# A change to a kernel

A Trainium2 kernel in Tile for eight cores. Each change is traced through the code before it is run; then its result is given, and at the end why.

## The inputs

From the reference program:

~~~python
kernel_name = 'mk_flamingo_gated_d1_seqx_r8_ebb956'
~~~

The reference program's inputs, by name, type and shape, before any split over the cores:

~~~text
x: bfloat16 [32, 100, 128]
ctx_1024: bfloat16 [32, 1444, 128]
g_xattn: bfloat16 [1]
g_ffn: bfloat16 [1]
L0_xattn_Wq: bfloat16 [128, 128]
L0_xattn_Wk: bfloat16 [128, 128]
L0_xattn_Wv: bfloat16 [128, 128]
L0_xattn_Wo: bfloat16 [128, 128]
L0_xattn_bo: bfloat16 [128]
L0_ffn_router_w: bfloat16 [8, 128]
L0_ffn_w1: bfloat16 [8, 128, 256]
L0_ffn_w2: bfloat16 [8, 256, 128]
~~~

## The kernel

This version passes the check below.

~~~python
import numpy as np
from concourse import bass, mybir
F32 = mybir.dt.float32
BF = mybir.dt.bfloat16
ALU = mybir.AluOpType
ACT = mybir.ActivationFunctionType
ENG = mybir.EngineType
CORES = ("core_a", "core_b", "hbm")
NB, T, D, E = 4, 100, 128, 8
NK = 448
def input_shard_spec():
    return {"x": (CORES, None, None), "ctx_1024": (CORES, None, None)}
def kernel(tc, ins, outs):
    nc = tc.nc
    x, ctx, out = ins["x"], ins["ctx_1024"], outs[0]
    SCALE = float(1.0 / np.sqrt(np.float32(8)))
    uid = [0]
    with (
        tc.sbuf_pool(name="sb", bufs=1) as sb,
        tc.psum_pool(name="ps", bufs=1) as ps,
        tc.manual_schedule(engines={ENG.PE, ENG.Activation, ENG.DVE, ENG.Pool, ENG.SP}),
    ):
        def bank(k, shape, dt=F32, nb=1):
            uid[0] += 1
            n = int(np.prod(shape[1:]))
            t = ps.tile(
                [128, nb * (512 if dt == F32 else 1024)], dt, offset=2048 * k, name=f"b{k}_{uid[0]}"
            )
            v = t[0 : shape[0], 0:n]
            if len(shape) == 3:
                v = v.rearrange("p (a b) -> p a b", a=shape[1])
            elif len(shape) == 4:
                v = v.rearrange("p (a b c) -> p a b c", a=shape[1], b=shape[2])
            return v
        def S(shape, dt, nm):
            return sb.tile(shape, dt, name=nm)
        xt = S([T, 2, 2, D], BF, "xt")
        nc.sync.dma_start(
            out=xt[:].rearrange("p h j d -> p h (j d)"),
            in_=x.rearrange("b t d -> (b t d)").rearrange("(h p f) -> p h f", h=2, p=T),
        )
        ct = S([T, NB, D], BF, "ct")
        nc.scalar.dma_start(out=ct[:], in_=ctx[:, 0:T, :].rearrange("b t d -> t b d"))
        wa = {n: S([D, D], BF, "wa" + n) for n in ["Wk", "Wq", "Wv", "Wo"]}
        nc.sync.dma_start(out=wa["Wk"][:], in_=ins["L0_xattn_Wk"][:, :])
        nc.sync.dma_start(out=wa["Wq"][:], in_=ins["L0_xattn_Wq"][:, :])
        nc.scalar.dma_start(out=wa["Wv"][:], in_=ins["L0_xattn_Wv"][:, :])
        nc.sync.dma_start(out=wa["Wo"][:], in_=ins["L0_xattn_Wo"][:, :])
        gs = S([T, 2], BF, "gs")
        nc.sync.dma_start(out=gs[:, 0:1], in_=ins["g_xattn"][:].partition_broadcast(T))
        nc.sync.dma_start(out=gs[:, 1:2], in_=ins["g_ffn"][:].partition_broadcast(T))
        bo = S([T, D], BF, "bo")
        nc.sync.dma_start(out=bo[:], in_=ins["L0_xattn_bo"][:].partition_broadcast(T))
        rw = S([E, D], BF, "rw")
        nc.sync.dma_start(out=rw[:], in_=ins["L0_ffn_router_w"][:, :])
        w1s = S([D, E, 256], BF, "w1s")
        nc.sync.dma_start(out=w1s[:], in_=ins["L0_ffn_w1"].rearrange("e d f -> d e f"))
        w2s = S([128, E, 2, D], BF, "w2s")
        nc.sync.dma_start(
            out=w2s[:].rearrange("p e c d -> p e (c d)"),
            in_=ins["L0_ffn_w2"].rearrange("e (p c) d -> p e (c d)", c=2),
        )
        scr = S([1, 2], F32, "scr")
        nc.vector.memset(scr[:], 0.0)
        nc.scalar.activation(scr[:, 1:2], scr[:, 0:1], ACT.Exp)
        identb = S([128, 128], BF, "identb")
        nc.gpsimd.memset(identb[:], 1.0)
        nc.gpsimd.affine_select(
            identb[:], identb[:], pattern=[[-1, 128]], compare_op=ALU.is_equal, fill=0.0, base=0, channel_multiplier=1
        )
        tri = S([128, 64], BF, "tri")
        nc.vector.memset(tri[:], 1.0)
        for hh in range(2):
            tv = tri[64 * hh : 64 * hh + 64, :]
            nc.gpsimd.affine_select(
                tv, tv, pattern=[[1, 64]], compare_op=ALU.is_ge, fill=0.0, base=0, channel_multiplier=-1
            )
        hm3 = S([128, 4, 4], F32, "hm3")
        nc.vector.memset(hm3[:], 1.0)
        nc.gpsimd.affine_select(
            hm3[:], hm3[:], pattern=[[-32, 4], [-8, 4]], compare_op=ALU.is_ge, fill=0.0, base=0, channel_multiplier=1
        )
        nc.gpsimd.affine_select(
            hm3[:], hm3[:], pattern=[[32, 4], [8, 4]], compare_op=ALU.is_ge, fill=0.0, base=7, channel_multiplier=-1
        )
        mhalf = S([T, 1], F32, "mhalf")
        nc.vector.memset(mhalf[:], -0.5)
        identf = S([128, 128], F32, "identf")
        nc.vector.tensor_copy(identf[:], identb[:])
        hm = S([128, 4], F32, "hm")
        nc.vector.tensor_reduce(
            hm[:], hm3[:].rearrange("p g j -> p j g"), axis=mybir.AxisListType.X, op=ALU.max
        )
        ctT = S([D, NK], BF, "ctT")
        nc.vector.memset(ctT[:, 400:NK], 0.0)
        vx = S([128, 4, 16, 9], BF, "vx")
        nc.vector.memset(vx[:, :, :, 8:9], 1.0)
        pA = [[S([128, 828], BF, f"pA{h}{g}") for g in range(2)] for h in range(2)]
        pB = [[S([128, 288], BF, f"pB{h}{g}") for g in range(2)] for h in range(2)]
        for h in range(2):
            for g in range(2):
                nc.vector.memset(pA[h][g][:, 800:828], 0.0)
        hTs = [S([128, 2, 428], BF, f"hT{i}") for i in range(3)]
        for i in range(3):
            nc.vector.memset(hTs[i][:, :, 400:428], 0.0)
        def ln_stats(src, nm):
            st = S([T, 2, 6], F32, nm + "st")
            mv = S([T, 2, 2], F32, nm + "mv")
            ve = S([T, 2], F32, nm + "ve")
            rs = S([T, 2], F32, nm + "rs")
            for j in range(2):
                nc.vector.bn_stats(st[:, j, :], src[:, j, :])
            for j in range(2):
                nc.vector.bn_aggr(mv[:, j, :], st[:, j, :])
            nc.vector.tensor_scalar(ve[:], mv[:, :, 1], 1e-5, None, ALU.add)
            nc.gpsimd.tensor_tensor(rs[:], ve[:], mhalf[:].to_broadcast([T, 2]), ALU.pow)
            return mv, rs
        def ln_apply(dst, src, mv, rs):
            for j in range(2):
                nc.vector.tensor_scalar(
                    dst[:, j, :], src[:, j, :], mv[:, j, 0:1], rs[:, j : j + 1], ALU.subtract, ALU.mult
                )
        ln1 = [ln_stats(xt[:, h, :, :], f"l1{h}") for h in range(2)]
        pst = bank(0, [128, 4, T], BF)
        for b in range(NB):
            nc.tensor.transpose(pst[:, b, :], ct[:, b, :], identb[0:T, 0:T])
        nc.scalar.copy(ctT[:, 0:400].rearrange("p (b t) -> p b t", b=4), pst)
        pswk = bank(1, [128, D], BF)
        nc.tensor.transpose(pswk, wa["Wk"][:], identb[:])
        WkT = S([128, D], BF, "WkT")
        nc.scalar.copy(WkT[:], pswk)
        psw = bank(2, [128, 3, D], BF)
        for i, n in enumerate(["Wq", "Wv", "Wo"]):
            nc.tensor.transpose(psw[:, i, :], wa[n][:], identb[:])
        wT = S([128, 3, D], BF, "wT")
        nc.scalar.copy(wT[:], psw)
        WqT, WvT, WoT = (wT[:, i, :] for i in range(3))
        psk = bank(3, [128, NK])
        nc.tensor.matmul(psk, WkT[:], ctT[:], start=True, stop=True)
        kT = S([128, NK], BF, "kT")
        nc.scalar.copy(kT[:], psk)
        psv = bank(0, [128, 2, 2, D])
        for hf in range(2):
            for ab in range(2):
                for bi in range(2):
                    k0 = (2 * hf + bi) * T + 64 * ab
                    nc.tensor.matmul(
                        psv[64 * bi : 64 * bi + 64, hf, ab, :], ctT[:, k0 : k0 + 64], WvT, start=True, stop=True
                    )
        qx = S([128, NB, 4, T], BF, "qx")
        xn = [S([T, 2, D], BF, f"xn{h}") for h in range(2)]
        def query(h):
            ln_apply(xn[h], xt[:, h, :, :], *ln1[h])
            px = bank(6, [128, 2, T], BF)
            for j in range(2):
                nc.tensor.transpose(px[:, j, :], xn[h][:, j, :], identb[0:T, 0:T])
            xnT = S([128, 2 * T], BF, f"xnT{h}")
            nc.vector.tensor_copy(xnT[:].rearrange("p (t j) -> p j t", j=2), px)
            psq = bank(7, [128, 2, T])
            nc.tensor.matmul(psq.rearrange("p b t -> p (b t)"), WqT, xnT[:], start=True, stop=True)
            for j in range(4):
                o = qx[:, 2 * h : 2 * h + 2, j, :]
                if j % 2 == 0:
                    nc.vector.tensor_scalar(o, psq, hm[:, j : j + 1], None, ALU.mult)
                else:
                    nc.scalar.mul(o, psq, hm[:, j : j + 1])
        def scores(h, gp, which):
            k = 2 * gp if which == 0 else 4
            uid[0] += 1
            s = ps.tile([128, 2, 512], F32, offset=2048 * k, name=f"s{uid[0]}")
            for gi in range(2):
                g = 2 * gp + gi
                r = slice(32 * g, 32 * g + 32)
                for bi in range(2):
                    b = 2 * h + bi
                    o = slice(64 * bi, 64 * bi + 64)
                    if which == 0:
                        nc.tensor.matmul(
                            s[o, gi, 0:400], kT[r, b * T : b * T + 64],
                            qx[r, b, :, :].rearrange("p j t -> p (j t)"), start=True, stop=True,
                        )
                    else:
                        nc.tensor.matmul(
                            s[o, gi, 0:144], kT[r, b * T + 64 : b * T + 128], qx[r, b, :, 64:T],
                            start=True, stop=True,
                        )
            return s
        def expo(h, gp, which, s):
            n = 400 if which == 0 else 144
            p = (pA if which == 0 else pB)[h][gp]
            nc.scalar.activation(
                p[:, 0 : 2 * n].rearrange("p (g f) -> p g f", g=2), s[:, :, 0:n], ACT.Exp, scale=SCALE
            )
        def mask(h, gp, which):
            m = 64 if which == 0 else 36
            p = (pA if which == 0 else pB)[h][gp]
            n = 800 if which == 0 else 288
            v = p[:, 0:n].rearrange("p (g t) -> p g t", g=8)[:, :, 0:m]
            nc.vector.tensor_tensor(v, v, tri[:, 0:m].unsqueeze(1).to_broadcast([128, 8, m]), ALU.mult)
        def pv(h, gp, y):
            pyf = y
            for ab in range(2):
                for hh in range(8):
                    hd = gp * 8 + hh
                    for bi in range(2):
                        if ab == 0:
                            rr = slice(64 * bi, 64 * bi + 64)
                            nc.tensor.matmul(
                                pyf[:, bi, 9 * hd : 9 * hd + 9],
                                pA[h][gp][rr, hh * T : hh * T + 128],
                                vx[rr, 2 * h, hd, :],
                                start=(hd == 0), stop=False,
                            )
                        else:
                            rr = slice(64 * bi, 64 * bi + 36)
                            nc.tensor.matmul(
                                pyf[64:T, bi, 9 * hd : 9 * hd + 9],
                                pB[h][gp][rr, hh * 36 : hh * 36 + 36],
                                vx[rr, 2 * h + 1, hd, :],
                                start=False, stop=False,
                            )
            if gp == 1:
                for bi in range(2):
                    rr = slice(64 * bi, 64 * bi + 64)
                    nc.tensor.matmul(
                        pyf[:, bi, 144:153], pA[h][0][rr, 0:128], vx[rr, 2 * h, 0, :], start=False, stop=True
                    )
        rD = [S([T, 2, 16], F32, f"rD{h}") for h in range(2)]
        yn = [S([T, 2, D], BF, f"yn{h}") for h in range(2)]
        yT = [S([128, T, 2], BF, f"yT{h}") for h in range(2)]
        x1 = [S([T, 2, D], F32, f"x1{h}") for h in range(2)]
        x2 = [S([T, 2, D], F32, f"x2{h}") for h in range(2)]
        x2T = [S([128, 2, T], BF, f"x2T{h}") for h in range(2)]
        x2F = [S([128, 2, T], F32, f"x2F{h}") for h in range(2)]
        def norm_y(h, pyf):
            v = pyf[0:T, :, 0:144].rearrange("p b (h n) -> p b h n", n=9)
            nc.vector.reciprocal(rD[h][:], v[:, :, :, 8])
            nc.vector.tensor_tensor(
                yn[h][:].rearrange("p b (n d) -> p b n d", d=8), v[:, :, :, 0:8],
                rD[h][:].unsqueeze(3).to_broadcast([T, 2, 16, 8]), ALU.mult,
            )
        def y_T(h, copy):
            p = bank(6, [128, 2, T], BF)
            for bi in range(2):
                nc.tensor.transpose(p[:, bi, :], yn[h][:, bi, :], identb[0:T, 0:T])
            copy(yT[h][:].rearrange("p t j -> p (t j)"), p.rearrange("p b t -> p (b t)"))
        def wo(h):
            p = bank(7, [T, 2, D])
            for j in range(2):
                nc.tensor.matmul(p[:, j, :], yT[h][:, :, j], WoT, start=True, stop=True)
            return p
        def resid(h, p):
            nc.vector.scalar_tensor_tensor(x1[h][:], p, tg[:, 0:1], xb[:, h, :, :], ALU.mult, ALU.add)
        def x2_T(h):
            p = bank(6, [128, 2, T])
            for j in range(2):
                nc.tensor.transpose(p[:, j, :], x2[h][:, j, :], identf[0:T, 0:T])
            nc.scalar.copy(x2T[h][:], p)
            nc.scalar.copy(x2F[h][:], p)
        wg = [S([T, 2, E], F32, f"wg{h}") for h in range(2)]
        def logits(h):
            lg = bank(7, [T, 2, E])
            for j in range(2):
                nc.tensor.matmul(lg[:, j, :], x2F[h][:, j, :], rwT[:], start=True, stop=True)
            return lg
        def router(h, lg):
            ls = S([T, 2, E], F32, f"ls{h}")
            nc.vector.tensor_copy(ls[:], lg)
            m8 = S([T, 2, 8], F32, f"m8{h}")
            for j in range(2):
                nc.vector.max(m8[:, j, :], ls[:, j, :])
            dl = S([T, 2], F32, f"dl{h}")
            nc.vector.tensor_tensor(dl[:], m8[:, :, 0], m8[:, :, 1], ALU.subtract)
            th = S([T, 2], F32, f"th{h}")
            nc.scalar.activation(th[:], dl[:], ACT.Tanh, scale=0.5)
            w = wg[h]
            s = S([T, 2, E], F32, f"s{h}")
            bc = lambda ap: ap.to_broadcast([T, 2, E])
            nc.vector.tensor_tensor(w[:], ls[:], bc(m8[:, :, 0:1]), ALU.is_equal)
            nc.vector.tensor_tensor(s[:], ls[:], bc(m8[:, :, 1:2]), ALU.is_ge)
            tw = S([T, 2], F32, f"tw{h}")
            t2 = S([T, 2], F32, f"t2{h}")
            nc.vector.tensor_scalar(tw[:], th[:], tg[:, 1:2], None, ALU.mult)
            nc.vector.tensor_scalar(t2[:], th[:], nhg[:], phg[:], ALU.mult, ALU.add)
            nc.vector.tensor_tensor(w[:], w[:], bc(tw[:].unsqueeze(2)), ALU.mult)
            nc.vector.tensor_tensor(w[:], w[:], bc(t2[:].unsqueeze(2)), ALU.add)
            nc.vector.tensor_tensor(w[:], w[:], s[:], ALU.mult)
        def mm1(h, ep):
            uid[0] += 1
            p = ps.tile([128, 2, 512], F32, offset=2048 * 2 * (ep % 2), name=f"pH{uid[0]}")
            for ei in range(2):
                for c in range(2):
                    nc.tensor.matmul(
                        p[:, ei, c * 200 : c * 200 + 200],
                        w1s[:, 2 * ep + ei, :].rearrange("p (f c) -> p c f", c=2)[:, c, :],
                        x2T[h][:].rearrange("p j t -> p (j t)"),
                        start=True, stop=True,
                    )
            return p
        def gelu(u, p):
            nc.scalar.activation(hTs[u % 3][:, :, 0:400], p[:, :, 0:400], ACT.Gelu)
        def mm2(u, ep):
            p = bank(4 + u % 2, [128, 2, 2, D])
            for ei in range(2):
                for j in range(2):
                    for c in range(2):
                        o = c * 200 + j * T
                        nc.tensor.matmul(
                            p[:, ei, j, :], hTs[u % 3][:, ei, o : o + 128], w2s[:, 2 * ep + ei, c, :],
                            start=(c == 0), stop=(c == 1),
                        )
            return p
        acc = [S([T, 2, D], F32, f"acc{h}") for h in range(2)]
        ob = [S([T, 256], BF, f"ob{h}") for h in range(2)]
        def comb(h, ep, p):
            for ei in range(2):
                e = 2 * ep + ei
                for j in range(2):
                    src = x1[h] if e == 0 else acc[h]
                    dst = ob[h][:, j * D : j * D + D] if e == E - 1 else acc[h][:, j, :]
                    nc.vector.scalar_tensor_tensor(
                        dst, p[0:T, ei, j, :], wg[h][:, j, e : e + 1], src[:, j, :], ALU.mult, ALU.add
                    )
        every = S([T, 2, 8, 256], BF, "every")
        def send(h):
            ev = every[:, h, :, :]
            with tc.collective(replica_groups=[list(range(8))], shared_outs=[ev], sems=1) as cc:
                (recv,) = cc.sems
                inc = cc.remote_dma_broadcast_einops(ev, ob[h][:], remote_sem=recv, repeat="R p f -> S p R f")
                cc.wait_inc(recv, inc, acquire=[ev])
            dst = out.rearrange("b t d -> (b t d)").rearrange("(r h p f) -> h p r f", r=8, h=2, p=T)
            nc.sync.dma_start(out=dst[h], in_=ev)
        query(0)
        nc.scalar.copy(vx[:, :, :, 0:8], psv.rearrange("p h a (n d) -> p (h a) n d", d=8))
        a00 = scores(0, 0, 0)
        b00 = scores(0, 0, 1)
        expo(0, 0, 0, a00)
        query(1)
        a01 = scores(0, 1, 0)
        expo(0, 0, 1, b00)
        b01 = scores(0, 1, 1)
        mask(0, 0, 0)
        mask(0, 0, 1)
        expo(0, 1, 0, a01)
        expo(0, 1, 1, b01)
        a10 = scores(1, 0, 0)
        b10 = scores(1, 0, 1)
        y0 = ps.tile([128, 2, 512], F32, offset=2048 * 6, name="y0")
        pv(0, 0, y0)
        a11 = scores(1, 1, 0)
        expo(1, 0, 0, a10)
        mask(0, 1, 0)
        mask(0, 1, 1)
        pv(0, 1, y0)
        expo(1, 0, 1, b10)
        b11 = scores(1, 1, 1)
        norm_y(0, y0)
        mask(1, 0, 0)
        mask(1, 0, 1)
        expo(1, 1, 0, a11)
        y_T(0, nc.vector.tensor_copy)
        expo(1, 1, 1, b11)
        tg = S([T, 2], F32, "tg")
        nc.scalar.activation(tg[:], gs[:], ACT.Tanh)
        nc.scalar.activation(scr[:, 1:2], scr[:, 0:1], ACT.Gelu)
        xb = S([T, 2, 2, D], F32, "xb")
        nc.vector.scalar_tensor_tensor(
            xb[:].rearrange("p h j d -> p (h j) d"),
            bo[:].unsqueeze(1).to_broadcast([T, 4, D]), tg[:, 0:1],
            xt[:].rearrange("p h j d -> p (h j) d"), ALU.mult, ALU.add,
        )
        nhg = S([T, 1], F32, "nhg")
        phg = S([T, 1], F32, "phg")
        nc.vector.tensor_scalar(nhg[:], tg[:, 1:2], -0.5, None, ALU.mult)
        nc.vector.tensor_scalar(phg[:], tg[:, 1:2], 0.5, None, ALU.mult)
        o0 = wo(0)
        resid(0, o0)
        y1 = ps.tile([128, 2, 512], F32, offset=2048 * 4, name="y1")
        mask(1, 1, 0)
        mask(1, 1, 1)
        l20 = ln_stats(x1[0], "l20")
        pv(1, 0, y1)
        pv(1, 1, y1)
        norm_y(1, y1)
        psr = bank(7, [128, E], BF)
        nc.tensor.transpose(psr, rw[:], identb[0:E, 0:E])
        rwT = S([D, E], F32, "rwT")
        nc.scalar.copy(rwT[:], psr)
        y_T(1, nc.scalar.copy)
        ln_apply(x2[0], x1[0], *l20)
        o1 = wo(1)
        resid(1, o1)
        x2_T(0)
        l21 = ln_stats(x1[1], "l21")
        units = [(h, ep) for h in range(2) for ep in range(4)]
        pH = {0: mm1(*units[0])}
        lg0 = logits(0)
        pH[1] = mm1(*units[1])
        router(0, lg0)
        ln_apply(x2[1], x1[1], *l21)
        gelu(0, pH[0])
        x2_T(1)
        pW = {}
        for u in range(8):
            if u + 1 < 8:
                gelu(u + 1, pH[u + 1])
            pW[u] = mm2(u, units[u][1])
            if u + 2 < 8:
                pH[u + 2] = mm1(*units[u + 2])
            comb(*units[u], pW[u])
            if u == 0:
                lg1 = logits(1)
                router(1, lg1)
            if u == 3:
                send(0)
        send(1)
~~~

## The check

Each version is built for the chip and then run in the instruction-level simulator with its race detector on. The run must end, and the outputs must be finite and agree with the reference within bounds. A version can fail by a data race, a semaphore race, a deadlock, NaN or inf, wrong values, a read of memory that it has not written, or a refusal by the build. The simulator fills memory that was never written with NaN and refuses most reads of bytes that still belong to an earlier tile. Tile gives a tile its slot at its first write; tiles of one tag take their slots in the order in which the code first writes them, while other ready work may be reordered; a deadlock over slots is found when the kernel is built.

## Change 1, to the kernel above

~~~diff
--- before.py
+++ after.py
@@ -39,13 +39,15 @@
             out=xt[:].rearrange("p h j d -> p h (j d)"),
             in_=x.rearrange("b t d -> (b t d)").rearrange("(h p f) -> p h f", h=2, p=T),
         )
-        ct = S([T, NB, D], BF, "ct")
-        nc.scalar.dma_start(out=ct[:], in_=ctx[:, 0:T, :].rearrange("b t d -> t b d"))
+        ct = S([T, 4, D], BF, "ct")
+        nc.scalar.dma_start(
+            out=ct[:].rearrange("q r d -> q (r d)"),
+            in_=ctx[:, 0:T, :].rearrange("b (p r) d -> b p (r d)", r=4),
+        )
         wa = {n: S([D, D], BF, "wa" + n) for n in ["Wk", "Wq", "Wv", "Wo"]}
         nc.sync.dma_start(out=wa["Wk"][:], in_=ins["L0_xattn_Wk"][:, :])
         nc.sync.dma_start(out=wa["Wq"][:], in_=ins["L0_xattn_Wq"][:, :])
         nc.scalar.dma_start(out=wa["Wv"][:], in_=ins["L0_xattn_Wv"][:, :])
-        nc.sync.dma_start(out=wa["Wo"][:], in_=ins["L0_xattn_Wo"][:, :])
         gs = S([T, 2], BF, "gs")
         nc.sync.dma_start(out=gs[:, 0:1], in_=ins["g_xattn"][:].partition_broadcast(T))
         nc.sync.dma_start(out=gs[:, 1:2], in_=ins["g_ffn"][:].partition_broadcast(T))
@@ -53,6 +55,7 @@
         nc.sync.dma_start(out=bo[:], in_=ins["L0_xattn_bo"][:].partition_broadcast(T))
         rw = S([E, D], BF, "rw")
         nc.sync.dma_start(out=rw[:], in_=ins["L0_ffn_router_w"][:, :])
+        nc.sync.dma_start(out=wa["Wo"][:], in_=ins["L0_xattn_Wo"][:, :])
         w1s = S([D, E, 256], BF, "w1s")
         nc.sync.dma_start(out=w1s[:], in_=ins["L0_ffn_w1"].rearrange("e d f -> d e f"))
         w2s = S([128, E, 2, D], BF, "w2s")
@@ -74,6 +77,13 @@
             tv = tri[64 * hh : 64 * hh + 64, :]
             nc.gpsimd.affine_select(
                 tv, tv, pattern=[[1, 64]], compare_op=ALU.is_ge, fill=0.0, base=0, channel_multiplier=-1
+            )
+        ntri = S([128, 36], BF, "ntri")
+        nc.vector.memset(ntri[:], 0.0)
+        for hh in range(2):
+            tv = ntri[64 * hh : 64 * hh + 64, :]
+            nc.gpsimd.affine_select(
+                tv, tv, pattern=[[1, 36]], compare_op=ALU.is_ge, fill=-1e30, base=0, channel_multiplier=-1
             )
         hm3 = S([128, 4, 4], F32, "hm3")
         nc.vector.memset(hm3[:], 1.0)
@@ -122,24 +132,42 @@
                 )
         ln1 = [ln_stats(xt[:, h, :, :], f"l1{h}") for h in range(2)]
         pst = bank(0, [128, 4, T], BF)
-        for b in range(NB):
-            nc.tensor.transpose(pst[:, b, :], ct[:, b, :], identb[0:T, 0:T])
-        nc.scalar.copy(ctT[:, 0:400].rearrange("p (b t) -> p b t", b=4), pst)
-        pswk = bank(1, [128, D], BF)
-        nc.tensor.transpose(pswk, wa["Wk"][:], identb[:])
-        WkT = S([128, D], BF, "WkT")
-        nc.scalar.copy(WkT[:], pswk)
-        psw = bank(2, [128, 3, D], BF)
-        for i, n in enumerate(["Wq", "Wv", "Wo"]):
-            nc.tensor.transpose(psw[:, i, :], wa[n][:], identb[:])
-        wT = S([128, 3, D], BF, "wT")
-        nc.scalar.copy(wT[:], psw)
-        WqT, WvT, WoT = (wT[:, i, :] for i in range(3))
-        psk = bank(3, [128, NK])
-        nc.tensor.matmul(psk, WkT[:], ctT[:], start=True, stop=True)
+        for r in range(4):
+            nc.tensor.transpose(pst[:, r, :], ct[:, r, :], identb[0:T, 0:T])
+        nc.scalar.copy(
+            ctT[:, 0:400].rearrange("p (b q r) -> p r b q", b=4, r=4), pst.rearrange("p r (b q) -> p r b q", b=4)
+        )
+        def wtrans(n, k, eng):
+            p = bank(k, [128, D], BF)
+            nc.tensor.transpose(p, wa[n][:], identb[:])
+            w = S([128, D], BF, n + "T")
+            eng(w[:], p)
+            return w[:]
+        WkT = wtrans("Wk", 1, nc.scalar.copy)
+        WqT = wtrans("Wq", 2, nc.scalar.copy)
+        psk = bank(4, [128, NK])
+        nc.tensor.matmul(psk, WkT, ctT[:], start=True, stop=True)
         kT = S([128, NK], BF, "kT")
         nc.scalar.copy(kT[:], psk)
-        psv = bank(0, [128, 2, 2, D])
+        WvT = wtrans("Wv", 3, nc.scalar.copy)
+        qx = [S([128, 2, 4, T], BF, f"qx{h}") for h in range(2)]
+        xn = [S([T, 2, D], BF, f"xn{h}") for h in range(2)]
+        def query_T(h, copy):
+            px = bank(6, [128, 2, T], BF)
+            for j in range(2):
+                nc.tensor.transpose(px[:, j, :], xn[h][:, j, :], identb[0:T, 0:T])
+            xnT = S([128, 2 * T], BF, f"xnT{h}")
+            copy(xnT[:].rearrange("p (t j) -> p j t", j=2), px)
+            return xnT
+        def q_mm(xnT, k):
+            psq = bank(k, [128, 2, T])
+            nc.tensor.matmul(psq.rearrange("p b t -> p (b t)"), WqT, xnT[:], start=True, stop=True)
+            return psq
+        ln_apply(xn[0], xt[:, 0, :, :], *ln1[0])
+        xnT0 = query_T(0, nc.vector.tensor_copy)
+        q0a = q_mm(xnT0, 7)
+        q0b = q_mm(xnT0, 2)
+        psv = bank(5, [128, 2, 2, D])
         for hf in range(2):
             for ab in range(2):
                 for bi in range(2):
@@ -147,42 +175,41 @@
                     nc.tensor.matmul(
                         psv[64 * bi : 64 * bi + 64, hf, ab, :], ctT[:, k0 : k0 + 64], WvT, start=True, stop=True
                     )
-        qx = S([128, NB, 4, T], BF, "qx")
-        xn = [S([T, 2, D], BF, f"xn{h}") for h in range(2)]
-        def query(h):
-            ln_apply(xn[h], xt[:, h, :, :], *ln1[h])
-            px = bank(6, [128, 2, T], BF)
-            for j in range(2):
-                nc.tensor.transpose(px[:, j, :], xn[h][:, j, :], identb[0:T, 0:T])
-            xnT = S([128, 2 * T], BF, f"xnT{h}")
-            nc.vector.tensor_copy(xnT[:].rearrange("p (t j) -> p j t", j=2), px)
-            psq = bank(7, [128, 2, T])
-            nc.tensor.matmul(psq.rearrange("p b t -> p (b t)"), WqT, xnT[:], start=True, stop=True)
-            for j in range(4):
-                o = qx[:, 2 * h : 2 * h + 2, j, :]
-                if j % 2 == 0:
-                    nc.vector.tensor_scalar(o, psq, hm[:, j : j + 1], None, ALU.mult)
-                else:
-                    nc.scalar.mul(o, psq, hm[:, j : j + 1])
-        def scores(h, gp, which):
-            k = 2 * gp if which == 0 else 4
+        for i in range(2):
+            nc.vector.tensor_scalar(qx[0][:, :, i, :], q0a, hm[:, i : i + 1], None, ALU.mult)
+        for i in range(2, 4):
+            nc.scalar.mul(qx[0][:, :, i, :], q0b, hm[:, i : i + 1])
+        tg = S([T, 2], F32, "tg")
+        nc.scalar.activation(tg[:], gs[:], ACT.Tanh)
+        nc.scalar.copy(vx[:, :, :, 0:8], psv.rearrange("p h a (n d) -> p (h a) n d", d=8))
+        def stile(k):
             uid[0] += 1
-            s = ps.tile([128, 2, 512], F32, offset=2048 * k, name=f"s{uid[0]}")
+            return ps.tile([128, 2, 512], F32, offset=2048 * k, name=f"s{uid[0]}")
+        def scores(h, gp, which, k):
+            s = stile(k)
+            for gi in range(2):
+                g = 2 * gp + gi
+                r = slice(32 * g, 32 * g + 32)
+                if which == 1:
+                    nc.tensor.matmul(
+                        s[:, gi, 0:144].rearrange("p (j t) -> p j t", j=4), identb[:],
+                        ntri[:].unsqueeze(1).to_broadcast([128, 4, 36]), start=True, stop=False,
+                    )
             for gi in range(2):
                 g = 2 * gp + gi
                 r = slice(32 * g, 32 * g + 32)
                 for bi in range(2):
-                    b = 2 * h + bi
+                    k0 = (2 * h + bi) * T
                     o = slice(64 * bi, 64 * bi + 64)
                     if which == 0:
                         nc.tensor.matmul(
-                            s[o, gi, 0:400], kT[r, b * T : b * T + 64],
-                            qx[r, b, :, :].rearrange("p j t -> p (j t)"), start=True, stop=True,
+                            s[o, gi, 0:400], kT[r, k0 : k0 + 64],
+                            qx[h][r, bi, :, :].rearrange("p j t -> p (j t)"), start=True, stop=True,
                         )
                     else:
                         nc.tensor.matmul(
-                            s[o, gi, 0:144], kT[r, b * T + 64 : b * T + 128], qx[r, b, :, 64:T],
-                            start=True, stop=True,
+                            s[o, gi, 0:144], kT[r, k0 + 64 : k0 + 128], qx[h][r, bi, :, 64:T],
+                            start=False, stop=True,
                         )
             return s
         def expo(h, gp, which, s):
@@ -191,103 +218,99 @@
             nc.scalar.activation(
                 p[:, 0 : 2 * n].rearrange("p (g f) -> p g f", g=2), s[:, :, 0:n], ACT.Exp, scale=SCALE
             )
-        def mask(h, gp, which):
-            m = 64 if which == 0 else 36
-            p = (pA if which == 0 else pB)[h][gp]
-            n = 800 if which == 0 else 288
-            v = p[:, 0:n].rearrange("p (g t) -> p g t", g=8)[:, :, 0:m]
-            nc.vector.tensor_tensor(v, v, tri[:, 0:m].unsqueeze(1).to_broadcast([128, 8, m]), ALU.mult)
-        def pv(h, gp, y):
-            pyf = y
-            for ab in range(2):
-                for hh in range(8):
-                    hd = gp * 8 + hh
-                    for bi in range(2):
-                        if ab == 0:
-                            rr = slice(64 * bi, 64 * bi + 64)
-                            nc.tensor.matmul(
-                                pyf[:, bi, 9 * hd : 9 * hd + 9],
-                                pA[h][gp][rr, hh * T : hh * T + 128],
-                                vx[rr, 2 * h, hd, :],
-                                start=(hd == 0), stop=False,
-                            )
-                        else:
-                            rr = slice(64 * bi, 64 * bi + 36)
-                            nc.tensor.matmul(
-                                pyf[64:T, bi, 9 * hd : 9 * hd + 9],
-                                pB[h][gp][rr, hh * 36 : hh * 36 + 36],
-                                vx[rr, 2 * h + 1, hd, :],
-                                start=False, stop=False,
-                            )
-            if gp == 1:
+        def mask(h, gp):
+            v = pA[h][gp][:, 0:800].rearrange("p (g t) -> p g t", g=8)[:, :, 0:64]
+            nc.vector.tensor_tensor(v, v, tri[:].unsqueeze(1).to_broadcast([128, 8, 64]), ALU.mult)
+        def pv(h, gp, ab, y):
+            for hh in range(8):
+                hd = gp * 8 + hh
                 for bi in range(2):
-                    rr = slice(64 * bi, 64 * bi + 64)
-                    nc.tensor.matmul(
-                        pyf[:, bi, 144:153], pA[h][0][rr, 0:128], vx[rr, 2 * h, 0, :], start=False, stop=True
-                    )
-        rD = [S([T, 2, 16], F32, f"rD{h}") for h in range(2)]
+                    if ab == 0:
+                        rr = slice(64 * bi, 64 * bi + 64)
+                        nc.tensor.matmul(
+                            y[:, bi, 9 * hd : 9 * hd + 9], pA[h][gp][rr, hh * T : hh * T + 128],
+                            vx[rr, 2 * h, hd, :], start=(hd == 0), stop=False,
+                        )
+                    else:
+                        rr = slice(64 * bi, 64 * bi + 36)
+                        nc.tensor.matmul(
+                            y[64:T, bi, 9 * hd : 9 * hd + 9], pB[h][gp][rr, hh * 36 : hh * 36 + 36],
+                            vx[rr, 2 * h + 1, hd, :], start=False, stop=False,
+                        )
+        def pv_close(h, y):
+            for bi in range(2):
+                rr = slice(64 * bi, 64 * bi + 64)
+                nc.tensor.matmul(
+                    y[:, bi, 144:153], pA[h][0][rr, 0:128], vx[rr, 2 * h, 0, :], start=False, stop=True
+                )
+        rD = S([T, 2, 2, 16], F32, "rD")
         yn = [S([T, 2, D], BF, f"yn{h}") for h in range(2)]
         yT = [S([128, T, 2], BF, f"yT{h}") for h in range(2)]
         x1 = [S([T, 2, D], F32, f"x1{h}") for h in range(2)]
-        x2 = [S([T, 2, D], F32, f"x2{h}") for h in range(2)]
+        x2 = [S([T, 2, D], BF, f"x2{h}") for h in range(2)]
         x2T = [S([128, 2, T], BF, f"x2T{h}") for h in range(2)]
-        x2F = [S([128, 2, T], F32, f"x2F{h}") for h in range(2)]
+        x1F = [S([128, 2, T], F32, f"x1F{h}") for h in range(2)]
         def norm_y(h, pyf):
             v = pyf[0:T, :, 0:144].rearrange("p b (h n) -> p b h n", n=9)
-            nc.vector.reciprocal(rD[h][:], v[:, :, :, 8])
+            nc.vector.reciprocal(rD[:, h, :, :], v[:, :, :, 8])
             nc.vector.tensor_tensor(
                 yn[h][:].rearrange("p b (n d) -> p b n d", d=8), v[:, :, :, 0:8],
-                rD[h][:].unsqueeze(3).to_broadcast([T, 2, 16, 8]), ALU.mult,
-            )
-        def y_T(h, copy):
-            p = bank(6, [128, 2, T], BF)
+                rD[:, h, :, :].unsqueeze(3).to_broadcast([T, 2, 16, 8]), ALU.mult,
+            )
+        def y_T(h, k, copy):
+            p = bank(k, [128, 2, T], BF)
             for bi in range(2):
                 nc.tensor.transpose(p[:, bi, :], yn[h][:, bi, :], identb[0:T, 0:T])
             copy(yT[h][:].rearrange("p t j -> p (t j)"), p.rearrange("p b t -> p (b t)"))
-        def wo(h):
-            p = bank(7, [T, 2, D])
+        def wo(h, k):
+            p = bank(k, [T, 2, D])
             for j in range(2):
                 nc.tensor.matmul(p[:, j, :], yT[h][:, :, j], WoT, start=True, stop=True)
             return p
         def resid(h, p):
             nc.vector.scalar_tensor_tensor(x1[h][:], p, tg[:, 0:1], xb[:, h, :, :], ALU.mult, ALU.add)
-        def x2_T(h):
-            p = bank(6, [128, 2, T])
-            for j in range(2):
-                nc.tensor.transpose(p[:, j, :], x2[h][:, j, :], identf[0:T, 0:T])
-            nc.scalar.copy(x2T[h][:], p)
-            nc.scalar.copy(x2F[h][:], p)
+        def x1_T(h, k, copy):
+            p = bank(k, [128, 2, T])
+            for j in range(2):
+                nc.tensor.transpose(p[:, j, :], x1[h][:, j, :], identf[0:T, 0:T])
+            copy(x1F[h][:], p)
+        def x2_T(h, k, copy):
+            p = bank(k, [128, 2, T], BF)
+            for j in range(2):
+                nc.tensor.transpose(p[:, j, :], x2[h][:, j, :], identb[0:T, 0:T])
+            copy(x2T[h][:], p)
         wg = [S([T, 2, E], F32, f"wg{h}") for h in range(2)]
-        def logits(h):
-            lg = bank(7, [T, 2, E])
-            for j in range(2):
-                nc.tensor.matmul(lg[:, j, :], x2F[h][:, j, :], rwT[:], start=True, stop=True)
+        rt = [dict(
+            ls=S([T, 2, E], F32, f"ls{h}"), m8=S([T, 2, 8], F32, f"m8{h}"), dl=S([T, 2], F32, f"dl{h}"),
+            th=S([T, 2], F32, f"th{h}"), s=S([T, 2, E], F32, f"s{h}"), q=S([T, 2, E], F32, f"q{h}"),
+        ) for h in range(2)]
+        bc = lambda ap: ap.to_broadcast([T, 2, E])
+        def logits(h, k):
+            lg = bank(k, [T, 2, E])
+            for j in range(2):
+                nc.tensor.matmul(lg[:, j, :], x1F[h][:, j, :], rwT[:], start=True, stop=True)
             return lg
-        def router(h, lg):
-            ls = S([T, 2, E], F32, f"ls{h}")
-            nc.vector.tensor_copy(ls[:], lg)
-            m8 = S([T, 2, 8], F32, f"m8{h}")
-            for j in range(2):
-                nc.vector.max(m8[:, j, :], ls[:, j, :])
-            dl = S([T, 2], F32, f"dl{h}")
-            nc.vector.tensor_tensor(dl[:], m8[:, :, 0], m8[:, :, 1], ALU.subtract)
-            th = S([T, 2], F32, f"th{h}")
-            nc.scalar.activation(th[:], dl[:], ACT.Tanh, scale=0.5)
-            w = wg[h]
-            s = S([T, 2, E], F32, f"s{h}")
-            bc = lambda ap: ap.to_broadcast([T, 2, E])
-            nc.vector.tensor_tensor(w[:], ls[:], bc(m8[:, :, 0:1]), ALU.is_equal)
-            nc.vector.tensor_tensor(s[:], ls[:], bc(m8[:, :, 1:2]), ALU.is_ge)
-            tw = S([T, 2], F32, f"tw{h}")
-            t2 = S([T, 2], F32, f"t2{h}")
-            nc.vector.tensor_scalar(tw[:], th[:], tg[:, 1:2], None, ALU.mult)
-            nc.vector.tensor_scalar(t2[:], th[:], nhg[:], phg[:], ALU.mult, ALU.add)
-            nc.vector.tensor_tensor(w[:], w[:], bc(tw[:].unsqueeze(2)), ALU.mult)
-            nc.vector.tensor_tensor(w[:], w[:], bc(t2[:].unsqueeze(2)), ALU.add)
-            nc.vector.tensor_tensor(w[:], w[:], s[:], ALU.mult)
+        def router_a(h, lg, rs):
+            r = rt[h]
+            nc.vector.tensor_tensor(r["ls"][:], lg, bc(rs[:].unsqueeze(2)), ALU.mult)
+            for j in range(2):
+                nc.vector.max(r["m8"][:, j, :], r["ls"][:, j, :])
+            nc.vector.tensor_tensor(r["dl"][:], r["m8"][:, :, 0], r["m8"][:, :, 1], ALU.subtract)
+            nc.vector.tensor_tensor(r["q"][:], r["ls"][:], bc(r["m8"][:, :, 0:1]), ALU.is_equal)
+            nc.vector.tensor_tensor(r["s"][:], r["ls"][:], bc(r["m8"][:, :, 1:2]), ALU.is_ge)
+        def router_b(h):
+            r = rt[h]
+            nc.scalar.activation(r["th"][:], r["dl"][:], ACT.Tanh, scale=0.5)
+            nc.vector.tensor_scalar(r["s"][:], r["s"][:], phg[:], None, ALU.mult)
+            nc.vector.scalar_tensor_tensor(r["q"][:], r["q"][:], tg[:, 1:2], r["s"][:], ALU.mult, ALU.subtract)
+        def router_c(h):
+            r = rt[h]
+            for j in range(2):
+                nc.vector.scalar_tensor_tensor(
+                    wg[h][:, j, :], r["q"][:, j, :], r["th"][:, j : j + 1], r["s"][:, j, :], ALU.mult, ALU.add
+                )
         def mm1(h, ep):
-            uid[0] += 1
-            p = ps.tile([128, 2, 512], F32, offset=2048 * 2 * (ep % 2), name=f"pH{uid[0]}")
+            p = stile(2 * (ep % 2))
             for ei in range(2):
                 for c in range(2):
                     nc.tensor.matmul(
@@ -310,16 +333,28 @@
                             start=(c == 0), stop=(c == 1),
                         )
             return p
-        acc = [S([T, 2, D], F32, f"acc{h}") for h in range(2)]
+        prod = [S([T, 2, 2, D], BF, f"prod{i}") for i in range(3)]
+        accx = [S([T, 2, D], F32, f"accx{h}") for h in range(2)]
         ob = [S([T, 256], BF, f"ob{h}") for h in range(2)]
-        def comb(h, ep, p):
+        def comb(u, h, ep, p):
+            w = wg[h][:, :, 2 * ep : 2 * ep + 2].rearrange("p j e -> p e j").unsqueeze(3)
+            nc.vector.tensor_tensor(prod[u % 3][:], p[0:T], w.to_broadcast([T, 2, 2, D]), ALU.mult)
+        def acc(u, ep, pa):
             for ei in range(2):
-                e = 2 * ep + ei
+                nc.tensor.matmul(
+                    pa[:], identb[0:T, :], prod[u % 3][:, ei, :, :].rearrange("p j d -> p (j d)"),
+                    start=(ep == 0 and ei == 0), stop=(ep == 2 and ei == 1),
+                )
+        def comb_last(h, p, pa):
+            nc.vector.tensor_tensor(
+                accx[h][:], x1[h][:], pa[0:T].rearrange("p (j d) -> p j d", j=2), ALU.add
+            )
+            for ei in range(2):
+                e = 6 + ei
                 for j in range(2):
-                    src = x1[h] if e == 0 else acc[h]
-                    dst = ob[h][:, j * D : j * D + D] if e == E - 1 else acc[h][:, j, :]
+                    dst = ob[h][:, j * D : j * D + D] if e == E - 1 else accx[h][:, j, :]
                     nc.vector.scalar_tensor_tensor(
-                        dst, p[0:T, ei, j, :], wg[h][:, j, e : e + 1], src[:, j, :], ALU.mult, ALU.add
+                        dst, p[0:T, ei, j, :], wg[h][:, j, e : e + 1], accx[h][:, j, :], ALU.mult, ALU.add
                     )
         every = S([T, 2, 8, 256], BF, "every")
         def send(h):
@@ -330,87 +365,115 @@
                 cc.wait_inc(recv, inc, acquire=[ev])
             dst = out.rearrange("b t d -> (b t d)").rearrange("(r h p f) -> h p r f", r=8, h=2, p=T)
             nc.sync.dma_start(out=dst[h], in_=ev)
-        query(0)
-        nc.scalar.copy(vx[:, :, :, 0:8], psv.rearrange("p h a (n d) -> p (h a) n d", d=8))
-        a00 = scores(0, 0, 0)
-        b00 = scores(0, 0, 1)
+        a00 = scores(0, 0, 0, 0)
+        nc.gpsimd.tensor_scalar(xn[1][:, 0, :], xt[:, 1, 0, :], ln1[1][0][:, 0, 0:1], ln1[1][1][:, 0:1], ALU.subtract, ALU.mult)
+        nc.gpsimd.tensor_scalar(xn[1][:, 1, :], xt[:, 1, 1, :], ln1[1][0][:, 1, 0:1], ln1[1][1][:, 1:2], ALU.subtract, ALU.mult)
         expo(0, 0, 0, a00)
-        query(1)
-        a01 = scores(0, 1, 0)
+        xnT1 = query_T(1, nc.vector.tensor_copy)
+        a01 = scores(0, 1, 0, 2)
+        expo(0, 1, 0, a01)
+        q1 = q_mm(xnT1, 7)
+        qs1 = S([128, 2, T], BF, "qs1")
+        nc.vector.tensor_copy(qs1[:], q1)
+        b00 = scores(0, 0, 1, 4)
         expo(0, 0, 1, b00)
-        b01 = scores(0, 1, 1)
-        mask(0, 0, 0)
-        mask(0, 0, 1)
-        expo(0, 1, 0, a01)
+        for i in range(4):
+            nc.vector.tensor_scalar(qx[1][:, :, i, :], qs1[:], hm[:, i : i + 1], None, ALU.mult)
+        bt = S([T, D], F32, "bt")
+        xb = S([T, 2, 2, D], F32, "xb")
+        nc.gpsimd.tensor_scalar(bt[:], bo[:], tg[:, 0:1], None, ALU.mult)
+        nc.gpsimd.tensor_tensor(
+            xb[:].rearrange("p h j d -> p (h j) d"), bt[:].unsqueeze(1).to_broadcast([T, 4, D]),
+            xt[:].rearrange("p h j d -> p (h j) d"), ALU.add,
+        )
+        b01 = scores(0, 1, 1, 0)
         expo(0, 1, 1, b01)
-        a10 = scores(1, 0, 0)
-        b10 = scores(1, 0, 1)
-        y0 = ps.tile([128, 2, 512], F32, offset=2048 * 6, name="y0")
-        pv(0, 0, y0)
-        a11 = scores(1, 1, 0)
+        mask(0, 0)
+        y0 = stile(6)
+        pv(0, 0, 0, y0)
+        mask(0, 1)
+        a10 = scores(1, 0, 0, 2)
         expo(1, 0, 0, a10)
-        mask(0, 1, 0)
-        mask(0, 1, 1)
-        pv(0, 1, y0)
+        pv(0, 1, 0, y0)
+        pv(0, 0, 1, y0)
+        a11 = scores(1, 1, 0, 4)
+        expo(1, 1, 0, a11)
+        pv(0, 1, 1, y0)
+        pv_close(0, y0)
+        rst = S([E, 6], F32, "rst")
+        rmv = S([E, 2], F32, "rmv")
+        rwc = S([E, D], F32, "rwc")
+        nc.vector.bn_stats(rst[:], rw[:])
+        nc.vector.bn_aggr(rmv[:], rst[:])
+        nc.vector.tensor_scalar(rwc[:], rw[:], rmv[:, 0:1], None, ALU.subtract)
+        phg = S([T, 1], F32, "phg")
+        nc.vector.tensor_scalar(phg[:], tg[:, 1:2], 0.5, None, ALU.mult)
+        norm_y(0, y0)
+        b10 = scores(1, 0, 1, 0)
         expo(1, 0, 1, b10)
-        b11 = scores(1, 1, 1)
-        norm_y(0, y0)
-        mask(1, 0, 0)
-        mask(1, 0, 1)
-        expo(1, 1, 0, a11)
-        y_T(0, nc.vector.tensor_copy)
+        b11 = scores(1, 1, 1, 2)
         expo(1, 1, 1, b11)
-        tg = S([T, 2], F32, "tg")
-        nc.scalar.activation(tg[:], gs[:], ACT.Tanh)
-        nc.scalar.activation(scr[:, 1:2], scr[:, 0:1], ACT.Gelu)
-        xb = S([T, 2, 2, D], F32, "xb")
-        nc.vector.scalar_tensor_tensor(
-            xb[:].rearrange("p h j d -> p (h j) d"),
-            bo[:].unsqueeze(1).to_broadcast([T, 4, D]), tg[:, 0:1],
-            xt[:].rearrange("p h j d -> p (h j) d"), ALU.mult, ALU.add,
-        )
-        nhg = S([T, 1], F32, "nhg")
-        phg = S([T, 1], F32, "phg")
-        nc.vector.tensor_scalar(nhg[:], tg[:, 1:2], -0.5, None, ALU.mult)
-        nc.vector.tensor_scalar(phg[:], tg[:, 1:2], 0.5, None, ALU.mult)
-        o0 = wo(0)
+        mask(1, 0)
+        WoT = wtrans("Wo", 0, nc.vector.tensor_copy)
+        y_T(0, 6, nc.vector.tensor_copy)
+        mask(1, 1)
+        o0 = wo(0, 7)
         resid(0, o0)
-        y1 = ps.tile([128, 2, 512], F32, offset=2048 * 4, name="y1")
-        mask(1, 1, 0)
-        mask(1, 1, 1)
-        l20 = ln_stats(x1[0], "l20")
-        pv(1, 0, y1)
-        pv(1, 1, y1)
-        norm_y(1, y1)
-        psr = bank(7, [128, E], BF)
-        nc.tensor.transpose(psr, rw[:], identb[0:E, 0:E])
+        y1 = stile(4)
+        pv(1, 0, 0, y1)
+        pv(1, 1, 0, y1)
+        psr = bank(1, [128, E])
+        nc.tensor.transpose(psr, rwc[:], identf[0:E, 0:E])
         rwT = S([D, E], F32, "rwT")
         nc.scalar.copy(rwT[:], psr)
-        y_T(1, nc.scalar.copy)
+        nc.scalar.activation(scr[:, 1:2], scr[:, 0:1], ACT.Gelu)
+        x1_T(0, 6, nc.scalar.copy)
+        l20 = ln_stats(x1[0], "l20")
+        pv(1, 0, 1, y1)
+        pv(1, 1, 1, y1)
+        pv_close(1, y1)
+        norm_y(1, y1)
+        lg0 = logits(0, 7)
         ln_apply(x2[0], x1[0], *l20)
-        o1 = wo(1)
+        x2_T(0, 6, nc.scalar.copy)
+        units = [(h, ep) for h in range(2) for ep in range(4)]
+        y_T(1, 4, nc.vector.tensor_copy)
+        router_a(0, lg0, l20[1])
+        o1 = wo(1, 5)
         resid(1, o1)
-        x2_T(0)
+        pH = {0: mm1(*units[0])}
+        gelu(0, pH[0])
+        router_b(0)
+        pH[1] = mm1(*units[1])
+        router_c(0)
+        x1_T(1, 7, nc.vector.tensor_copy)
         l21 = ln_stats(x1[1], "l21")
-        units = [(h, ep) for h in range(2) for ep in range(4)]
-        pH = {0: mm1(*units[0])}
-        lg0 = logits(0)
-        pH[1] = mm1(*units[1])
-        router(0, lg0)
-        ln_apply(x2[1], x1[1], *l21)
-        gelu(0, pH[0])
-        x2_T(1)
+        gelu(1, pH[1])
         pW = {}
+        pa = {}
         for u in range(8):
-            if u + 1 < 8:
+            h, ep = units[u]
+            if u > 0 and u + 1 < 8:
                 gelu(u + 1, pH[u + 1])
-            pW[u] = mm2(u, units[u][1])
+            pW[u] = mm2(u, ep)
             if u + 2 < 8:
                 pH[u + 2] = mm1(*units[u + 2])
-            comb(*units[u], pW[u])
+            if ep < 3:
+                comb(u, h, ep, pW[u])
+                if ep == 0:
+                    uid[0] += 1
+                    pa[h] = ps.tile([128, 256], F32, offset=2048 * (6 + h), name=f"pa{h}")
+                acc(u, ep, pa[h])
+            else:
+                comb_last(h, pW[u], pa[h])
             if u == 0:
-                lg1 = logits(1)
-                router(1, lg1)
+                lg1 = logits(1, 7)
+                ln_apply(x2[1], x1[1], *l21)
+                router_a(1, lg1, l21[1])
+                x2_T(1, 7, nc.vector.tensor_copy)
+            if u == 1:
+                router_b(1)
+                router_c(1)
             if u == 3:
                 send(0)
         send(1)
~~~

### Trace

1. Hunks in order.
- `ct` is loaded as `[T, 4, D]` with partition `b*25+p` and four tokens each. The Wo DMA moves later on the sync queue.
- New `ntri` `[128, 36]` (0 or -1e30).
- `pst` is transposed per `r`. `wtrans` uses banks 1, 2, 3 and later 0. `psk` goes to bank 4, `psv` to bank 5, q0 to banks 7 and 2. `qx` is split per `h`.
- `tg` moves early. `scores` takes a bank, and the second block is masked by an identity matmul. `mask` covers only `pA`. `pv` is split by `ab`, with `pv_close` separate.
- Router uses `x1F` and centred `rwc`. `x2` becomes BF. Router is split into a, b, c.
- `prod`, `acc` and `comb_last` accumulate experts 0 to 5 in PSUM `pa` (bank 6+h).
- Main order is rewritten; Pool takes `xn[1]`, `bt` and `xb`.

2. Does the context permutation cancel? `ct[q, r]` with q = b*25+p holds token 4p+r of batch b. `pst[:, r, q]` is copied through `"p (b q r) -> p r b q"`, so it lands in column b*100+4p+r. For b=3, p=24, r=3 that is 399. Columns 400 to 447 come from the memset. The DMA's sides are `[100, 512]` and `[4, 25, 512]`, both 51200 elements in the same row-major order, with contiguous 1024-byte runs. Whether the builder wants equal shapes is not visible in the printed lines; the Trainium skill's DMA page only takes each side's own slowest dimension (100 and 4, so 4 engines). This remains a residual risk.

3. Is any PSUM tile used after its bank's next tile is written? Program order per bank:
- Banks 0 and 1: `pst` and WkT (copied), a00 (`expo`), b01 (`expo`), b10 (`expo`), then WoT in bank 0 and `psr` in bank 1 (both copied), then pH0, pH2, pH4, pH6.
- Banks 2 and 3: WqT, WvT, q0b (read by ACT `mul` before a01), a01, a10, b11, pH1, pH3 and on.
- Banks 4 and 5: `psk`, `psv` (copied into `vx` before b00), b00, a11, y1, then `y_T(1, 4)` and o1 in 5, then `mm2` alternately.
- Bank 6: px0, px1, y0, yT0, x1T0, x2T0, pa0. Bank 7: q0a, q1 (copied to `qs1`), y0, o0, lg0, x1T1, lg1, x2T1, pa1.

Each last reader is written before the next tile's first write. lg0 is the close one: `router_a(0, lg0, ...)` precedes `x1_T(1, 7, ...)`. Likewise `router_a(1, lg1, ...)` precedes `x2_T(1, 7, ...)`, and pa1 opens at u=4. With queues in code order, all dependencies point backward, so no cycle forms.

4. Is the additive mask right and finite? `affine_select` keeps 0 where j-p >= 0 and fills -1e30 otherwise, separately in each half of 64. The identity matmul adds only zeros and one finite value, with `start=True` on 128 partitions, columns 0 to 143. The score matmul follows with `start=False` on 64 partitions and the same columns; its bits are set, so it accumulates. Exp of about -3.5e29 is 0. Rows 36 to 63 are wholly masked, and `pv` reads only `64*bi : 64*bi+36`. Diagonal j=p is kept, as `tri` kept it.

5. Do different row tiles write one bank here? In bank k+gi the full 128-row identity matmul comes first, then 32-row matmuls at row 32g, same row tile for both `bi`. The Trainium skill's PSUM page describes collisions between row tiles of one tiling mode running together; a full-height matmul covers the small tile's rows too, and matmuls complete in program order by its TensorE page. The two `gi` tiles are in separate banks. No concurrent pair appears, though this is the newest PSUM pattern.

6. Does the reordered `pv` keep its groups? `start=(hd == 0)` fires only in `pv(h, 0, 0, y)`, the first call on each bank. Sequence for y0: (gp 0, ab 0), (1, 0), (0, 1), (1, 1), close. Each ab=1 write finds its columns set by ab=0 of the same `hd`. For y1 the order is (0,0), (1,0), (0,1), (1,1). Masks precede: `mask(0, 1)` before `pv(0, 1, 0, y0)`, and `mask(1, 1)` before `pv(1, 1, 0, y1)`. Reads to column 828 at hh=7 meet the zeroed tail. Columns 144 to 152 start clear and are overwritten, then unused.

7. Queries: q0a and q0b are the same matmul in two banks, one read by DVE and one by ACT. `qx[0]` planes 0, 1 come from DVE and 2, 3 from ACT; `qx[1]` planes all come from `qs1`. Rounding to BF before a 0/1 factor changes nothing. `xn[1]` on Pool uses SBUF operands and two F32 `[T, 1]` scalars, `mv` and `rs` of `ln1[1]`, written earlier. Pool never touches PSUM in the new lines.

8. Is the router still the same function? `rwc` subtracts each expert row's mean over D, so x1·rwc equals (x1-mean)·rw; multiplying by `rs` gives the old logits. `psr` is F32, matching F32 `rwc` and `identf`. Weights: s' = s·g/2, q' = q·g - s', w = q'·th + s'. The top expert gets g(1+th)/2, the second g(1-th)/2, others 0. The old formula gives the same. `s` and `q` are written in `router_a` before b reads them. Rounding differs only at F32 level, so a top-2 flip needs near-ties.

9. Expert sum by hand. u=0: `prod[0]` from pW0 in bank 4, `pa0` start at ep 0, ei 0. u=1: `prod[1]`, accumulate. u=2: `prod[2]`, stop at ei 1. u=3: `comb_last` adds `x1 + pa`, then experts 6 and 7 in F32, the last into `ob`. u=4 restarts with pa1 and `prod[1]`, whose reader at u=1 is earlier on PE. `w` is permuted to `p e j`, matching `p[0:T]` as (ei, j, d). Products are rounded to BF, about 2^-9 relative per term, while the sum stays F32. Each DVE instruction has at most one PSUM input.

10. hTs: gelu(0) and gelu(1) precede the loop; `u > 0` avoids repeating gelu(1). u=0 runs mm2(0), pH2; u=1 runs gelu(2). At u=2, pH4 needs `x2T[1]`, written at u=0. At u=7, mm2 reads slot 1, written at u=6. `router_c(1)` at u=1 precedes the first `wg[1]` read at u=4.

11. Names: `xb`, `phg`, `WoT`, `rwT` and `tg` are all assigned before the closures that use them run. `nhg` has no remaining use. `acc` is now a function and its old list has no reader. Removing the `pB` masks leaves `pB` written by `expo` alone, before `pv` reads it.

12. Weighing: no lifetime, order or algebra fault was found. The riskiest new access is the accumulation of `kT` scores onto the identity-written mask, closed by `start=False, stop=True` over bits that `start=True` set on the same columns. Remaining doubts are the unequal DMA shapes of `ct` (H) and BF `prod` rounding (F). The forecast is a pass.

Verdict before the run: it passes the check (chance of passing: 77 in 100).

### Result

The version passed the check.

## Why change 1 passed

A near version deadlocked:

~~~text
concourse.bass_interp.DeadlockException: Deadlock detected!
Tile b7_38_616 (needed by I-617, InstMatmult from kernel.py::280) is waiting for a slot of tag 'offset=14336 bytes=2048 bufs=1 align_bytes=32' of pool 'ps' (bufs=1); all of that tag's slots are held by b7_37_611.
If the tiles on a line above must be live at the same time, raise bufs= for their tag or give some of them another tag.
If tiles on the same bytes must be live at the same time, give one of them other bytes, for example with offset= or a larger ring window.
Core 0, ins I-618, InstMatmult from kernel.py::280 deadlocked waiting for instruction I-617, InstMatmult from kernel.py::280 to start in instruction I-618
[cut]
~~~

From that version to this one:

~~~diff
--- before.py
+++ after.py
@@ -470,7 +470,7 @@
                 lg1 = logits(1, 7)
                 ln_apply(x2[1], x1[1], *l21)
+                router_a(1, lg1, l21[1])
                 x2_T(1, 7, nc.vector.tensor_copy)
             if u == 1:
-                router_a(1, lg1, l21[1])
                 router_b(1)
                 router_c(1)
~~~

Every `ps` tile sits at a fixed byte offset with one slot, so the first write of the next tile on a bank's bytes waits for the last use of the tiles written there earlier. Bank 7 is tightest at u=0: `lg1 = logits(1, 7)` is followed by `x2_T(1, 7, nc.vector.tensor_copy)`. Between them, `router_a(1, lg1, l21[1])` multiplies the logits by `rs` into `ls`, the only read of `lg1`.

The near version put that call under `if u == 1:`. Offset 14336 is 2048·7. Counting `uid` through the code gives 37 for `lg1` and 38 for the `x2_T` tile, so the message's `b7_37_611` and `b7_38_616` are those two, and I-617 and I-618 are likely the two transposes. The transposes need the slot. The slot needs the read of `lg1` in `router_a`. On DVE that read stands behind the copy of the `x2_T` result, and that copy needs the transposes. The message prints the slot and the PE wait; the DVE part is read from the code.

The rule comes from the message (`bufs=1`, one holder) together with the code's order under `manual_schedule`. In the kernel before the change, `router(1, lg1)` stood directly after `logits(1)`. The near version's deadlock stopped it at the slot wait; a pass in the simulator settles nothing about a chip.

The trace in hindsight. The forecast was right. Step 3 decided it: it lists bank 7 as ending with lg1, x2T1, pa1 and closes the pair with `router_a(1, lg1, ...)` preceding `x2_T(1, 7, ...)`, the very order the near version broke. Step 12 named the mask accumulation as riskiest instead; the near run shows bank 7 was the tighter place. Recounted: column 399, 51200 elements, 1024-byte runs, 4 engines, column end 828, `prod` slots 0, 1, 2, 1, and weights g(1+th)/2 and g(1-th)/2. Two open doubts are settled for the check: the builder accepts the unequal `ct` DMA shapes (step 2), which rested on an unseen rule, and BF `prod` stays within bounds (steps 9 and 12).

To carry over. When a manually scheduled change moves a reader of a one-slot PSUM tile, check that it still comes before any same-engine instruction that depends, directly or through other engines, on the next tile on those bytes.
